# A change to a kernel

A Trainium2 kernel in raw Bass. Each change is traced through the code before it is run; then its result is given, and at the end why.

## The inputs

From the reference program:

~~~python
kernel_name = 'mk_macaron_d2_jaxref_r8_38a9f0'
~~~

The reference program's inputs, by name, type and shape:

~~~text
L0_attn_x: float32 [4, 512, 128]
L0_attn_w_attn: float32 [256, 128]
L0_attn_b_attn: float32 [256]
L0_attn_w_k2: float32 [128, 128]
L0_attn_b_k2: float32 [128]
L0_attn_w_proj: float32 [128, 128]
L0_attn_b_proj: float32 [128]
L0_ffn_W1: float32 [512, 128]
L0_ffn_b1: float32 [512]
L0_ffn_W2: float32 [128, 512]
L0_ffn_b2: float32 [128]
L1_attn_W_attn: float32 [128, 384]
L1_attn_b_attn: float32 [384]
L1_attn_W_proj: float32 [128, 128]
L1_attn_b_proj: float32 [128]
L1_ffn_Wr: float32 [128, 8]
L1_ffn_W1: float32 [8, 128, 512]
L1_ffn_W2: float32 [8, 512, 128]
~~~

## The kernel

This version passes the check below. Parts that the changes do not touch are left out, as marked.

~~~python
from contextlib import ExitStack
import numpy as np
import concourse.bass as bass
from concourse import mybir
F32 = mybir.dt.float32
F32R = mybir.dt.float32r
BF16 = mybir.dt.bfloat16
I32 = mybir.dt.int32
ALU = mybir.AluOpType
ACT = mybir.ActivationFunctionType
AX = mybir.AxisListType
P = 128
D = 128
B, T = 4, 512
NT = T // P
H, HD = 16, 8
HL = 4
NS = H // HL
VW = 32
FF = 512
NF = FF // P
E, CAP = 8, B * T // 8
LG = 256
FE = 512
NG = CAP // P
NTOK = B * T
LN_EPS = 1e-5
DEN_EPS = 1e-6
SCALE = 1.0 / np.sqrt(HD)
# ... lines 30 to 35 stand in the diff
    p = np.arange(P)[:, None]
    f = np.arange(P)[None, :]
    parts = {
        "ident": (p == f),
        "key_before": (p < f),
        "key_upto": (p <= f),
        "add_q": np.where(f > p, MASKED, 0.0),
        "add_k": np.where(p > f, MASKED, 0.0),
        "same_head": (p // HD == f // HD),
        "same_head_v": (p // HD == np.arange(H * VW)[None, :] // VW),
        "ones": np.ones((P, P)),
# ... lines 47 to 52 stand in the diff
    for name, a in parts.items():
        CONST_COLS[name] = (col, col + a.shape[1])
        col += a.shape[1]
    return np.concatenate([np.asarray(a, np.float32) for a in parts.values()], axis=1)
CONSTS = constants()
SEMS = """held loaded experts_loaded first_loaded xt_low w_abs w_sum w_scale w_half w_low
w_tern zeroed pad_zero stats moments var_eps rstd normed xt_mm xt_ready x2_mm x2_ready ffn_h ffn_act
ffn_out ffn_base ffn_x x_in0 x_in1 x_in2 x_in3 qkv_mm proj_evac split_hi split_lo q_kept k_kept xset0 xset1 mset0 mset1 v_kept v_in ma_q ma_k
ma_hi ma_lo mq_kept mk_kept state_in ka_t_mm ka_tok v_aug smax_mm smax_red max_t
max_t_evac st_mm exp_done pv_mm y_evac y_t rcp y_norm err err_pad ma_mm ma_masked
# ... lines 63 to 70 stand in the diff
EXP_PAIRS = [(kt, qt) for kt in range(NT) for qt in range(kt, NT)]
DIAGONAL = [EXP_PAIRS.index((t, t)) for t in range(NT)]
# ... lines 73 to 75 left out
def build(nc, x_in, bias_cols, w_attn_t, w_k2_t, w_proj_t, b_proj, w1_t, w2_t, b2,
          l1_w, l1_bv, l1_wp, l1_bp, wr, mw1, mw2, consts, out):
    ctx = ExitStack()
    with ctx:
        def sb(name, shape, dt=F32):
            return ctx.enter_context(nc.sbuf_tensor("sb_" + name, shape, dt))
        def psum(name, shape):
# ... lines 83 to 89 stand in the diff
        accum = [psum(f"accum{i}", [P, 512]) for i in range(2)]
        turn = [psum(f"turn{i}", [P, 512]) for i in range(2)]
        max_banks = [turn[1], accum[1]]
        cst = sb("cst", [P, CONSTS.shape[1]])
        def const(name):
            a, b = CONST_COLS[name]
            return cst[:, a:b]
        ident = const("ident")
# ... lines 98 to 115 left out
        values_of = [sb(f"values_{i}", [P, NT, D]) for i in range(2)]
# ... lines 117 to 120 left out
        with nc.sbuf_tensor("sb_xsets", [P, 2, T], F32R) as x_sets:
            pass
        with nc.sbuf_tensor("sb_v_high", [P, 2, T], F32) as v_high:
# ... lines 124 to 127 left out
        mv = [sb(f"mv_{i}", [P, NT, 2]) for i in range(2)]
        ve = [sb(f"ve_{i}", [P, NT]) for i in range(2)]
        rstd = [sb(f"rstd_{i}", [P, NT]) for i in range(2)]
        qf = sb("qf", [P, T])
        kf = sb("kf", [P, T])
        yT = w1
        qs = sb("qs", [P, 2, T], F32R)
        ks = sb("ks", [P, 2, T], F32R)
        kaf = sb("kaf", [P, T])
        with nc.sbuf_tensor("sb_qa_pad", [P, H, T], F32R) as qa_pad:
# ... lines 138 to 150 stand in the diff
            pass
        banks = sb("work", [P, NPAIR, 512])
        work = banks[:, 0:8].rearrange("p (n a) c -> p n a c", a=2)
        tmp = banks[:, 8]
        spare_bank = banks[:, 9]
        hidden_acts = [h_act, h_too]
        qfs, kfs = feat[:, 0], feat[:, 1]
        y_ar = sb("y_ar", [P, NT, D])
        y_tmp = [sb(f"y_tmp{i}", [P, T]) for i in range(2)]
        def tokens(a):
# ... lines 161 to 167 stand in the diff
        mneg = sb("mneg", [P, NT, H])
        mT = qs[0:H, 0]
        rcp = sb("rcp", [P, NT * H])
        r8 = [sb(f"r8_{i}", [P, NT, E]) for i in range(6)]
        r1 = [sb(f"r1_{i}", [P, NT]) for i in range(9)]
        onehot_bf = sb("onehot_bf", [P, NT, E], BF16)
# ... lines 174 to 193 stand in the diff
        k_scr = dram("k_scr", [B, H, 4, HD, T])
# ... lines 195 to 202 stand in the diff
            return scr.rearrange("b h c d t -> (b h) c d t")[:, 3]
        def head_rows(scr, b, h, n):
            return scr[b, h].rearrange("c d t -> (c d) t")[0:n]
        def set_rows(scr, b, hs):
            return scr[b, HL * hs:HL * hs + HL].rearrange("h c d t -> (h c d) t")
# ... lines 208 to 211 left out
        def bc(ap, n):
            return ap.unsqueeze(1).broadcast_to([P, n, ap.shape[1]])
        def norm_first(b):
            return b + B * (b // B)
        def norm_second(b):
            return b + B * (b // B) + B
        def norm_of_entry(b):
            return 4 * B + b
        def norm_of_exit(b):
            return 5 * B + b
# ... lines 222 to 225 left out
        def hold(eng, sem, value):
            eng.wait_ge(sem, value)
            eng.sem_inc(s["held"], 1)
        block = ctx.enter_context(nc.Block())
        @block.sync
        def _(sp):
            sp.dma_start(x[0][:], tile_rows(x_in, 0)).then_inc(x_loaded[0], 16)
# ... lines 233 to 240 left out
            for n, (dst, src) in enumerate(loads):
                if n == FIRST_LOADS:
                    sp.dma_start(x[1][:], tile_rows(x_in, 1)).then_inc(x_loaded[1], 16)
                sp.dma_start(dst, src).then_inc(s["loaded"] if n >= FIRST_LOADS else s["first_loaded"], 16)
            for b in range(2, B):
                sp.dma_start(x[b][:], tile_rows(x_in, b)).then_inc(x_loaded[b], 16)
            sp.wait_ge(s["zeroed"], 1)
            zero = e_pad[:].rearrange("p t h v -> p (t h v)")
            by_set = last_rows(k_scr).rearrange("(s h) d t -> s h d t", h=HL)
            for dst in (last_rows(q_scr), last_rows(mk_scr), last_rows(k_scr)[:, 1:HD]):
# ... lines 251 to 260 stand in the diff
                for c, part in enumerate(order):
                    sp.dma_start(scr[:, c], hi_lo[:, part, :].bitcast(F32)).then_inc(kept, 16)
            def load_exp_set(b, hs):
                i, done = hs % 2, s[f"xset{hs % 2}"]
                for hl in range(HL):
                    sp.dma_start(ring[VW * hl:VW * hl + 3 * HD, i, hl].bitcast(F32),
                                 head_rows(q_scr, b, HL * hs + hl, 3 * HD)).then_inc(done, 16)
                sp.dma_start(x_sets[:, i].bitcast(F32), set_rows(k_scr, b, hs)).then_inc(done, 16)
            def load_max_set(b, hs):
                i, done = hs % 2, s[f"mset{hs % 2}"]
                for hl in range(HL):
                    sp.dma_start(ring[VW * hl:VW * hl + 3 * HD, 2 + i, hl].bitcast(F32),
                                 head_rows(k_scr, b, HL * hs + hl, 3 * HD)).then_inc(done, 16)
# ... lines 274 to 294 left out
            def max_row(b, hs):
                sp.dma_start(ring[3 * HD:3 * HD + 1, hs % 2].bitcast(F32),
                             mT[HL * hs:HL * hs + HL].bitcast(F32)).then_inc(s[f"xset{hs % 2}"], 16)
            def keep_values(b):
# ... lines 299 to 301 left out
                sp.dma_start(v_scr[b].rearrange("(t p) d -> p t d", p=P), values_of[b % 2][:]).then_inc(s["v_kept"], 16)
            def keep_softmax(b):
                hold(sp, s["split_lo"], 2 * b + 1)
                stack(qs, q_scr[b], s["q_kept"], (0, 1, 0))
                hold(sp, s["split_lo"], 2 * b + 2)
                stack(ks, k_scr[b], s["k_kept"], (0, 0, 1))
            def keep_features(b):
                hold(sp, s["ma_lo"], 2 * b + 1)
# ... lines 310 to 316 stand in the diff
            hold(sp, s["q_kept"], 48)
            hold(sp, s["k_kept"], 48)
# ... lines 319 to 346 left out
            for b in range(B):
# ... lines 348 to 358 left out
                        load_exp_set(b + 1, hs + 2 - NS)
                if b + 1 < B:
# ... lines 361 to 389 stand in the diff
                stack(qs, mq_scr[b], s["l1_qkept"], (0, 1, 0))
                hold(sp, s["l1_klo"], b + 1)
                stack(ks, mk_scr[b], s["l1_kkept"], (0, 0, 1))
            def load_l1(b, half):
                hold(sp, s["l1_qkept"], 48 * b + 48)
                hold(sp, s["l1_kkept"], 48 * b + 48)
# ... lines 396 to 407 left out
            for b in range(B):
                if b + 1 < B:
                    load_l1(b + 1, 0)
                if b + 2 < B:
# ... lines 412 to 424 stand in the diff
            pool.memset(e_pad[:], 0.0).then_inc(s["zeroed"], 1)
            pool.memset(v_next[:], 1.0).then_inc(s["zeroed"], 1)
            pool.memset(carry[:], 0.0).then_inc(s["zeroed"], 1)
            pool.memset(ring[:].bitcast(F32), 0.0).then_inc(s["zeroed"], 1)
            def rsqrt(r, i=0):
                hold(pool, s["moments"], NT * r + NT)
                pool.tensor_scalar(ve[i][:], mv[i][:, :, 1], LN_EPS, None, ALU.add).then_inc(s["var_eps"], 1)
                pool.wait_ge(s["var_eps"], r + 1)
                pool.tensor_tensor(rstd[i][:], ve[i][:], const("minus_half"), ALU.pow).then_inc(s["rstd"], 1)
            def add_bias(r, b, row, done):
                pool.wait_ge(s["normed"], NT * r + NT)
                pool.tensor_tensor(x[b][:], x[b][:], bc(rows[:, row, :], NT), ALU.add).then_inc(done, 1)
# ... lines 437 to 458 stand in the diff
            def low_features(b):
                low(s["ma_lo"], qaf[b][:], qfs, s["ma_hi"], 2 * b + 1)
# ... lines 461 to 468 left out
            def values(b):
                pool.wait_ge(s["pv_mm"], STEPS * b)
                pool.wait_ge(s["v_in"], 16 * b + 16)
                pool.tensor_copy(v_aug[:].rearrange("p t h v -> p (t h) v")[:, :, 0:HD],
                                 values_of[b % 2][:].rearrange("p t (h d) -> p (t h) d", d=HD)).then_inc(s["v_aug"], 1)
            def errors(b, hs):
# ... lines 475 to 477 left out
                value, answer = (a[:].rearrange("p t (s h d) -> p s t h d", s=NS, h=HL)[:, hs] for a in (v_next, y_ar))
# ... lines 479 to 496 left out
            pool.tensor_scalar(cols[:, NF + 5:NF + 6], cols[:, NF + 2:NF + 3], MA_SCALE, None, ALU.mult).then_inc(s["bias_prep"], 1)
            pool.tensor_copy(spare[:], const("spare_slot")).then_inc(s["bias_prep"], 1)
# ... lines 499 to 503 left out
            pool.memset(v_aug[:], 0.0).then_inc(s["zeroed"], 1)
            pool.wait_ge(s["zeroed"], 5)
            pool.memset(v_aug[:, :, :, HD:HD + 1], 1.0).then_inc(s["zeroed"], 1)
# ... lines 507 to 510 left out
            pool.memset(qa_pad[:].bitcast(F32), 0.0).then_inc(s["zeroed"], 1)
            pool.wait_ge(s["zeroed"], 6)
# ... lines 513 to 515 left out
            rsqrt(norm_first(2 * B - 1), (B - 1) % 2)
            add_bias(norm_first(2 * B - 1), B - 1, 0, s["ffn_base"])
# ... lines 518 to 525 stand in the diff
            pool.wait_ge(s["ffn_out"], 2 * B)
            for a in (h_act[:], v_low[:], v_high[:]):
                pool.memset(a, 0.0).then_inc(s["zeroed"], 1)
# ... lines 529 to 546 stand in the diff
            for b in range(B):
                if b + 2 < B:
# ... lines 549 to 572 stand in the diff
                act.wait_ge(s["xt_mm"], f + 1)
# ... lines 574 to 683 left out
            def relu_experts(m):
                def rows_in(n):
                    act.wait_ge(s["xg_t"], n + 1)
                    if n >= 2:
                        act.wait_ge(s["h_mm"], n - 1)
                    act.copy(y_tmp[n % 2][:, 0:CAP], turn[n % 2][:, 0:CAP]).then_inc(s["xg_evac"], 1)
# ... lines 690 to 756 left out
                attend(b)
            answers_turned(B - 1)
            turned_exit(B - 1)
            router_exp(2 * B - 1)
            act.wait_ge(s["scattered"], 16 * NT * 2 * B)
            relu_experts(1)
        @block.vector
        def _(dve):
            def moments(r, src, i=0):
                for t in range(NT):
                    dve.bn_stats(stats[i][:, t, :], src[:, t, :]).then_inc(s["stats"], 1)
                hold(dve, s["stats"], NT * r + NT)
                for t in range(NT):
                    dve.bn_aggr(mv[i][:, t, :], stats[i][:, t, :]).then_inc(s["moments"], 1)
# ... lines 771 to 777 stand in the diff
                normalise(r, src, dst, r % 2)
            def low(f):
                dve.wait_ge(s["xt_ready"], f + 1)
# ... lines 781 to 790 stand in the diff
                lg = bank[:, LG:LG + NT * E].rearrange("p (t e) -> p t e", e=E)
# ... lines 792 to 794 left out
                dve.tensor_tensor(r8[0][:], lg, r1[0][:].unsqueeze(2).broadcast_to([P, NT, E]), ALU.subtract).then_inc(s["lg_sub"], 1)
                dve.wait_ge(s["lg_sub"], r + 1)
                dve.scalar_tensor_tensor(out=r8[2][:].rearrange("p t e -> p (t e)"), in0=r8[0][:].rearrange("p t e -> p (t e)"),
                                         scalar=0.0, in1=const("down"), op0=ALU.is_ge, op1=ALU.mult).then_inc(s["top_cand"], 1)
# ... lines 799 to 804 left out
            def place(r, b, bank, places):
                dve.wait_ge(s["lg_exp"], r + 1)
                dve.tensor_reduce(r1[2][:], r8[1][:], AX.X, ALU.add).then_inc(s["top_sum"], 1)
# ... lines 808 to 812 left out
                dve.tensor_tensor(r8[4][:], rk, bc(carry[:], NT), ALU.add).then_inc(s["rank_a"], 1)
                dve.wait_ge(s["rank_a"], r + 1)
                dve.tensor_tensor(carry[:], carry[:], total, ALU.add).then_inc(s["rank_b"], 1)
                dve.tensor_tensor(r8[4][:], r8[4][:], r8[3][:], ALU.mult).then_inc(s["rank_c"], 1)
                dve.tensor_tensor(r8[5][:].rearrange("p t e -> p (t e)"), r8[3][:].rearrange("p t e -> p (t e)"),
                                  const("slot_base"), ALU.mult).then_inc(s["rank_c"], 1)
                dve.wait_ge(s["rank_c"], 2 * r + 2)
                dve.tensor_reduce(r1[4][:], r8[4][:], AX.X, ALU.add).then_inc(s["rank_d"], 1)
                dve.tensor_reduce(r1[5][:], r8[5][:], AX.X, ALU.add).then_inc(s["rank_d"], 1)
                dve.wait_ge(s["rank_d"], 2 * r + 2)
                dve.tensor_scalar(r1[6][:], r1[4][:], float(CAP), None, ALU.is_lt).then_inc(s["rank_e"], 1)
# ... lines 824 to 832 stand in the diff
                dve.tensor_tensor(places, r1[7][:], spare[:], ALU.add).then_inc(s["rank_j"], 1)
                dve.tensor_scalar(spare[:], spare[:], float(T), None, ALU.add).then_inc(s["rank_b"], 1)
# ... lines 835 to 839 left out
            def query_features(b):
                dve.scalar_tensor_tensor(out=qaf[b][:], in0=qf[:], scalar=0.02, in1=qf[:],
                                         op0=ALU.mult, op1=ALU.min).then_inc(s["ma_q"], 1)
# ... lines 843 to 855 left out
            def before_attention(b):
# ... lines 857 to 863 stand in the diff
                if b >= 2:
                    dve.wait_ge(s["v_kept"], 16 * b - 16)
                normalise(n, x[b], values_of[b % 2], n % 2)
# ... lines 867 to 888 left out
            def attention(b):
# ... lines 890 to 907 left out
                for n in range(2 * NT):
# ... lines 909 to 911 left out
                    dve.tensor_tensor(work[:, n % 4].rearrange("p a (h q) -> p (a h) q", h=HL),
                                      pair[n % 2][:].rearrange("p a (h q) -> p (a h) q", h=HL),
                                      bc(const("key_before"), 2 * HL), ALU.mult).then_inc(s["ma_masked"], 1)
                    if n % 2 == 1 and n // 2 < NT - 1:
                        dve.wait_ge(s["kv_mm"], (NT - 1) * b + n // 2 + 1)
                        dve.tensor_tensor(kv[:, n // 2, :], turn[0][:, 0:D], const("same_head"), ALU.mult).then_inc(s["kv_evac"], 1)
                dve.wait_ge(s["ym_mm"], NT * b + NT)
                dve.wait_ge(s["yar_evac"], b + 1)
                dve.scalar_tensor_tensor(out=yT[:], in0=accum[0][:], scalar=SCALE, in1=y_tmp[0][:],
                                         op0=ALU.mult, op1=ALU.add).then_inc(s["y_sum"], 1)
# ... lines 922 to 924 left out
                dve.wait_ge(s["attn_base"], b + 1)
# ... lines 926 to 933 stand in the diff
                    low(B + b + 2)
                if b:
                    place(b - 1, b - 1, accum[1], slot_all[:, NT * (b - 1):NT * b])
            dve.wait_ge(x_loaded[0], 16)
# ... lines 938 to 940 left out
            for i, w in enumerate((w1[:], w2_flat)):
                dve.tensor_reduce(wst[:, i:i + 1], w, AX.X, ALU.add, apply_absolute_value=True).then_inc(s["w_abs"], 1)
            normalise(0, x[0], xn_first[0])
            dve.wait_ge(s["w_sum"], 1)
            dve.tensor_scalar(wst[:, 2:4], turn[1][:, 0:2], 1.0 / (FF * D), 1e-8, ALU.mult, ALU.max).then_inc(s["w_scale"], 1)
            dve.wait_ge(s["w_scale"], 1)
            dve.tensor_scalar(wst[:, 4:6], wst[:, 2:4], 0.5, None, ALU.mult).then_inc(s["w_half"], 1)
            dve.tensor_scalar(wst[:, 6:8], wst[:, 2:4], -0.5, None, ALU.mult).then_inc(s["w_half"], 1)
# ... lines 949 to 956 left out
            dve.wait_ge(x_loaded[1], 16)
            norm(1, x[1], xn_first[1])
            for dst, name in ((ident_bf, "ident"), (add_q_bf, "add_q"), (add_k_bf, "add_k"),
                              (before_bf, "key_before"), (ones_bf, "ones")):
                dve.tensor_copy(dst[:], const(name)).then_inc(s["consts_bf"], 1)
            low(1)
# ... lines 963 to 969 stand in the diff
            maxima(0, 12, 16)
# ... lines 971 to 983 left out
            def relu_experts(m):
                for e in range(E):
                    n = E * m + e
                    dve.wait_ge(s["h_mm"], n + 1)
# ... lines 988 to 1002 stand in the diff
            def least(b, i):
                dve.wait_ge(s["l1_z"], 2 * b + i + 1)
                dve.tensor_scalar((tmp, spare_bank)[i], (qf, kf)[i][:], 0.0, None, ALU.min).then_inc(s["l1_min"], 1)
            def feature(b, i):
                dve.wait_ge(s["l1_exp"], 2 * b + i + 1)
                if i:
                    dve.wait_ge(s["l1_kt"], b)
                dve.scalar_tensor_tensor(out=(qaf[b], kaf)[i][:], in0=(qf, kf)[i][:], scalar=0.0, in1=(tmp, spare_bank)[i],
                                         op0=ALU.max, op1=ALU.add).then_inc(s["l1_feat"], 1)
            def split_keys(b):
                dve.wait_ge(s["l1_feat"], 2 * b + 2)
                dve.wait_ge(s["l1_kkept"], 48 * b)
                dve.tensor_copy(ks[:, 0, :], kaf[:]).then_inc(s["l1_khi"], 1)
                dve.wait_ge(s["l1_khi"], b + 1)
                dve.tensor_tensor(ks[:, 1, :], kaf[:], ks[:, 0, :].bitcast(F32), ALU.subtract).then_inc(s["l1_klo"], 1)
            def values(b):
                dve.wait_ge(s["l1_mm"], 3 * b + 3)
# ... lines 1020 to 1024 left out
                    dve.tensor_tensor(half[:, :, :, 0:HD], full[:, 2 * i:2 * i + 2], bias, ALU.add).then_inc(s["l1_vaug"], 1)
            def mask(b, t):
                for pr in range(2):
# ... lines 1028 to 1031 left out
                    dve.tensor_tensor(work[:, n % 4].rearrange("p a (h q) -> p (a h) q", h=HL),
                                      pair[n % 2][:].rearrange("p a (h q) -> p (a h) q", h=HL),
                                      bc(const("key_upto"), 2 * HL), ALU.mult).then_inc(s["l1_masked"], 1)
            def state(b, t):
# ... lines 1036 to 1040 left out
                dve.tensor_tensor(kv1[n % 2].rearrange("p (s c) -> p s c", s=NS), accum[1][:, 0:P].unsqueeze(1).broadcast_to([P, NS, P]),
                                  const("same_head_v").rearrange("p (s c) -> p s c", s=NS), ALU.mult).then_inc(s["l1_kvev"], 1)
            def divide(b, t):
# ... lines 1044 to 1046 left out
                dve.tensor_scalar(rcp[:, 0:H], y[:, :, HD], DEN_EPS, None, ALU.add).then_inc(s["l1_den"], 1)
                dve.wait_ge(s["l1_den"], g + 1)
                dve.reciprocal(rcp[:, H:2 * H], rcp[:, 0:H]).then_inc(s["l1_rcp"], 1)
                dve.wait_ge(s["l1_rcp"], g + 1)
                dve.tensor_tensor(y_ar[:, t, :].rearrange("p (h d) -> p h d", d=HD), y[:, :, 0:HD],
                                  rcp[:, H:2 * H].unsqueeze(2).broadcast_to([P, H, HD]), ALU.mult).then_inc(s["l1_yn"], 1)
# ... lines 1053 to 1064 stand in the diff
                enters = b + 2 < B
                mask(b, 1)
# ... lines 1067 to 1092 left out
                    state(b + 1, 0)
                divide(b, 3)
# ... lines 1095 to 1105 stand in the diff
                for i in range(2):
                    feature(b, i)
                split_keys(b)
# ... lines 1109 to 1115 stand in the diff
            normalise_exit(B - 1)
# ... lines 1117 to 1128 stand in the diff
                return pe.matmul(dst, lhsT, rhs, start=start, stop=stop, skip_group_check=True)
            def tile(a, t):
# ... lines 1131 to 1137 stand in the diff
                turn_tiles(turn[0], src).then_inc(s["xt_mm"], 1)
            def turn_second(f, src):
                pe.wait_ge(s["normed"], NT * norm_second(f) + NT)
                turn_tiles(turn[0], src).then_inc(s["x2_mm"], 1)
# ... lines 1142 to 1155 left out
            def output(f, between=None):
                if f:
                    pe.wait_ge(s["ffn_x"], f)
# ... lines 1159 to 1290 left out
            def attention(b):
# ... lines 1292 to 1323 left out
                for t in range(NT):
                    if t < NT - 1:
                        if t:
                            pe.wait_ge(s["kv_evac"], (NT - 1) * b + t)
                        mm(turn[0][:, 0:D], ka_tok[b][:, t, :], err[:, t, :], start=t == 0, stop=True).then_inc(s["kv_mm"], 1)
# ... lines 1329 to 1333 left out
            def after_attention(b):
                f = B + b
                output(f)
# ... lines 1337 to 1343 stand in the diff
                    logits(b - 1, f - 1, accum[1], xnT[(b - 1) % 2])
                if b + 2 < B:
# ... lines 1346 to 1367 left out
            pe.wait_ge(s["ffn_x"], B)
# ... lines 1369 to 1374 left out
            attention_out(B - 1)
            turn_first(B + 1, xn_third[1])
# ... lines 1377 to 1383 stand in the diff
            ranks(B - 1, accum[1])
            def experts(m):
                def turn_rows(e):
                    n = E * m + e
                    pe.wait_ge(xg_loaded[n % 4], 16 * (n // 4 + 1))
# ... lines 1389 to 1395 stand in the diff
                    pe.wait_ge(s["xg_evac"], n + 1)
                    if n >= 2:
                        pe.wait_ge(s["h_relu_v"], n - 1)
                        pe.wait_ge(s["h_relu_a"], n - 1)
                    for fb in range(NF):
                        last = mm(pair[n % 2][:, fb // 2, (fb % 2) * CAP:(fb % 2 + 1) * CAP],
                                  tile(mw1_sb[:, e, :], fb), y_tmp[n % 2][:, 0:CAP])
                    last.then_inc(s["h_mm"], 1)
                def down(e):
                    n = E * m + e
                    pe.wait_ge(s["h_relu_a"], n + 1)
                    pe.wait_ge(s["h_relu_v"], n + 1)
                    if n >= 2:
                        pe.wait_ge(s["ye_evac"], n - 1)
                    for g in range(NG):
                        for fb in range(NF):
                            last = mm(tile(accum[n % 2], g),
                                      work[:, n % 2, fb // 2, (fb % 2) * CAP + g * P:(fb % 2) * CAP + (g + 1) * P],
                                      mw2_sb[:, e, fb, :], start=fb == 0, stop=fb == NF - 1)
                    last.then_inc(s["ye_mm"], 1)
                turn_rows(0)
                up(0)
                turn_rows(1)
                for e in range(E):
                    if e + 1 < E:
                        up(e + 1)
                    if e + 2 < E:
                        turn_rows(e + 2)
                    down(e)
            pe.wait_ge(s["experts_loaded"], 16 * 2 * E)
            experts(0)
            def turn_norm(r, src):
                pe.wait_ge(s["normed"], NT * r + NT)
                turn_tiles(turn[1], src).then_inc(s["x2_mm"], 1)
# ... lines 1430 to 1442 left out
                    mm(dst[:], tile(l1w, i), xnT[0][:]).then_inc(s["l1_mm"], 1)
# ... lines 1444 to 1512 left out
            def project_out(b):
# ... lines 1514 to 1516 left out
                for t in range(NT):
                    last = mm(tile(turn[1], t), tile(yT, t), l1wp[:])
                last.then_inc(s["l1_out"], 1)
            def turn_exit(b):
# ... lines 1521 to 1527 stand in the diff
                if b:
                    turn_all_answers(b - 1)
# ... lines 1530 to 1535 left out
                if enters:
                    pe.wait_ge(s["l1_x"], b)
# ... lines 1538 to 1614 left out
~~~

## The check

Each version is built for the chip and then run in the instruction-level simulator with its race detector on. The run must end, and the outputs must be finite and agree with the reference within bounds. A version can fail by a data race, a semaphore race, a deadlock, NaN or inf, wrong values, a read of memory that it has not written, or a refusal by the build. The simulator fills memory that was never written with NaN and refuses most reads of bytes that still belong to an earlier tile.

## Change 1, to the kernel above

~~~diff
--- before.py
+++ after.py
@@ -30,6 +30,8 @@
 MA_SCALE = SCALE * 0.02
 NPAIR = NT * (NT + 1) // 2
 MASKED = -1e30
+RW = 2 * D + 2
+ID, GATE, OLD = D, D + 1, D + 2
 LOADS, FIRST_LOADS = 14, 4
 CONST_COLS = {}
 def constants():
@@ -47,6 +49,7 @@
         "minus_half": np.full((P, NT), -0.5),
         "down": np.broadcast_to(np.tile(np.arange(E, 0, -1.0), NT), (P, NT * E)),
         "slot_base": np.broadcast_to(np.tile(CAP * np.arange(E), NT), (P, NT * E)),
+        "spill_ids": np.kron(NTOK + (NTOK // P) * p + np.arange(NTOK // P)[None, :], [[1.0, 0.0]]),
         "spare_slot": NTOK + P * np.arange(NT)[None, :] + p,
     }
     col = 0
@@ -63,8 +66,7 @@
 kv_mm kv_evac ym_mm yar_mm yar_evac y_sum proj_mm attn_base attn_x lg_mm lg_max lg_sub lg_exp
 top_cand top_max top_onehot top_sum rank_mm rank_a rank_b rank_c rank_d rank_e rank_f rank_g
 rank_j scattered xg0 xg1 xg2 xg3 xg_t xg_evac h_mm h_relu_a h_relu_v ye_mm ye_evac
-ye_kept0 ye_kept1 last_gathered0 last_gathered1 last_gathered2 last_gathered3 gathered0 gathered1
-mixed l1_mm l1_z l1_min l1_exp l1_feat l1_hi l1_lo l1_khi l1_klo l1_vaug l1_kt
+ye_kept0 ye_kept1 ids_in places_in kept0 kept1 l1_mm l1_z l1_min l1_exp l1_feat l1_hi l1_lo l1_khi l1_klo l1_vaug l1_kt
 l1_ktok l1_qkept l1_kkept l1_stk0 l1_stk1 l1_s l1_masked l1_kv l1_kvev l1_y l1_yev l1_yt l1_den l1_rcp
 l1_yn l1_y1t l1_y1ev l1_out l1_base l1_x out_done consts_bf bias_prep""".split()
 MAX_PAIRS = [(qt, kt) for qt in range(NT) for kt in range(qt + 1)]
@@ -83,7 +85,7 @@
             return ctx.enter_context(nc.psum_tensor("ps_" + name, shape, F32))
         s = {n: ctx.enter_context(nc.semaphore("s_" + n)) for n in SEMS}
         ye_kept = [s["ye_kept0"], s["ye_kept1"]]
-        last_gathered = [s[f"last_gathered{b}"] for b in range(B)]
+        old_kept = [s["kept0"], s["kept1"]]
         x_loaded = [s[f"x_in{b}"] for b in range(B)]
         xg_loaded = [s["xg0"], s["xg1"], s["xg2"], s["xg3"]]
         pair = [psum(f"pair{i}", [P, 2, 512]) for i in range(2)]
@@ -138,13 +140,20 @@
             pass
         mw1_sb = sb("mw1", [P, E, FE])
         mw2_sb = sb("mw2", [P, E, NF, D])
+        with nc.sbuf_tensor("sb_wide_rows", [P, B, NT, RW], F32) as wide_rows:
+            pass
         ring = sb("ring", [P, NS, HL, T], F32R)
         with nc.sbuf_tensor("sb_v_low", [P, 2, T], F32) as v_low:
             pass
         m_sets = sb("m_sets", [P, 2, T], F32R)
         ka_stk = sb("ka_stk", [P, NS, T], F32R)
         v_aug = sb("v_aug", [P, NT, H, VW])
+        with nc.sbuf_tensor("sb_expert_rows", [P, 4, NG, RW], F32) as xg:
+            pass
+        with nc.sbuf_tensor("sb_exit_rows", [P, 2, NT, RW], F32) as exit_rows:
+            pass
         e_pad = sb("e_pad", [P, NT, H, VW])
+        beyond_e_pad = sb("beyond_e_pad", [P, 8 * RW - NT * H * VW])
         v_next = sb("v_next", [P, NT, D])
         err = v_next
         with nc.sbuf_tensor("sb_h_too", [P, NF, T], F32) as h_too, nc.sbuf_tensor("sb_feat", [P, 2, 2, T], F32R) as feat:
@@ -161,7 +170,8 @@
             return a[:].rearrange("p (t d) -> p t d", d=D)
         xn_first = [tokens(y_tmp[0]), tokens(y_tmp[1]), y_ar, v_next]
         xn_third = [tokens(qf), tokens(kf), tokens(kaf), y_ar]
-        xn_fourth = [tokens(y_tmp[0]), tokens(y_tmp[1]), tokens(yT), v_next]
+        rows_out = [[wide_rows[:, b] for b in range(B)], [exit_rows[:, b % 2] for b in range(B)]]
+        ye = [a[:, CAP:2 * CAP].rearrange("p (g d) -> p g d", d=D) for a in y_tmp]
         kv = sb("kv", [P, NT - 1, D])
         kv1 = [v_next[:].rearrange("p t d -> p (t d)"), w2[:].rearrange("p f d -> p (f d)")]
         mpart = sb("mpart", [P, NS, NPAIR, HL])
@@ -174,20 +184,14 @@
         carry = sb("carry", [P, E])
         spare = sb("spare", [P, NT])
         slot_all = sb("slot_all", [P, NTOK // P], I32)
-        gate_all = sb("gate_all", [P, NTOK // P])
-        xn_in, xn_out = values_of[0], values_of[1]
-        spent = e_pad[:].rearrange("p t h v -> p t (h v)")
-        xg = spent[:, :, 0:NG * D].rearrange("p n (g d) -> p n g d", d=D)
-        ye = spent[:, 0:2, NG * D:2 * NG * D].rearrange("p n (g d) -> p n g d", d=D)
-        def yg_tile(b, t):
-            return spent[:, 2 + t // 2, (NG + t % 2) * D:(NG + t % 2 + 1) * D] if b % 2 else spent[:, t, 0:D]
+        places_back = sb("places_back", [P, 4, NG], I32)
+        xn_in = values_of[0]
         def by_head(a):
             return a.rearrange("p t (h v) -> p t h v", v=VW)
         v_halves = [[v_aug[:, 0:2], v_aug[:, 2:4]], [by_head(h_act[:, 0:2]), by_head(h_act[:, 2:4])],
                     [by_head(v_low[:]), by_head(v_high[:])]]
         def v_tile(b, t):
             return v_halves[b % 3][t // 2][:, t % 2]
-        y_last = banks[:].rearrange("p b c -> p (b c)")[:, 0:B * NT * D].rearrange("p (b t d) -> p b t d", b=B, d=D)
         def dram(name, shape):
             return nc.dram_tensor(name, shape, F32, kind="Internal").ap()
         q_scr = dram("q_scr", [B, H, 4, HD, T])
@@ -195,8 +199,8 @@
         mq_scr = dram("mq_scr", [B, H, 4, HD, T])
         mk_scr = dram("mk_scr", [B, H, 4, HD, T])
         v_scr = dram("v_scr", [B, T, D])
-        xe_scr = dram("xe_scr", [2 * NTOK, D])
-        ye_scr = dram("ye_scr", [2 * NTOK, D])
+        xe_scr = [dram(f"xe_scr{m}", [2 * NTOK, RW]) for m in range(2)]
+        y_scr = [dram(f"y_scr{m}", [2 * NTOK, D]) for m in range(2)]
         def tile_rows(ap, b):
             return ap[bass.ds(b * T, T), :].rearrange("(t p) d -> p t d", p=P)
         def last_rows(scr):
@@ -251,10 +255,9 @@
                 n = dst.shape[0] * dst.shape[1] * dst.shape[2] // P
                 sp.dma_start(dst, zero[:, 0:n]).then_inc(s["pad_zero"], 16)
             sp.dma_start(by_set[:, 1:HL, 0], zero[0:(HL - 1) * B * NS, 0:T]).then_inc(s["pad_zero"], 16)
-            for half in range(2):
-                r0 = half * NTOK // 2
-                for dst in (xe_scr[r0:r0 + NTOK // 2], ye_scr[NTOK + r0:NTOK + r0 + NTOK // 2]):
-                    sp.dma_start(dst.rearrange("(p r) d -> p r d", p=P), zero[:, 0:1024]).then_inc(s["pad_zero"], 16)
+            for scr in xe_scr:
+                sp.dma_start(scr[0:NTOK].rearrange("(p r) d -> p r d", p=P)[:, :, 0:D],
+                             zero.rearrange("p (r d) -> p r d", d=D)).then_inc(s["pad_zero"], 16)
             sp.wait_ge(s["zeroed"], 2)
             sp.dma_start(by_set[:, 0, 0], v_next[0:B * NS].rearrange("p t d -> p (t d)")).then_inc(s["pad_zero"], 16)
             def stack(hi_lo, scr, kept, order):
@@ -310,7 +313,7 @@
                 stack(qfs, mq_scr[b], s["mq_kept"], (0, 1, 0))
                 hold(sp, s["ma_lo"], 2 * b + 2)
                 stack(kfs, mk_scr[b], s["mk_kept"], (0, 0, 1))
-            sp.wait_ge(s["pad_zero"], 144)
+            sp.wait_ge(s["pad_zero"], 112)
             keep_values(0)
             keep_values(1)
             keep_softmax(0)
@@ -361,29 +364,39 @@
                     hold(sp, s["max_t_evac"], b + 2)
                     for hs in range(2):
                         max_row(b + 1, hs)
+            for scr in xe_scr:
+                sp.dma_start(scr[0:NTOK].rearrange("(p r) d -> p r d", p=P)[:, :, ID:GATE + 1],
+                             const("spill_ids").rearrange("p (r d) -> p r d", d=2)).then_inc(s["ids_in"], 16)
             hold(sp, s["ma_mm"], 2 * NT * B)
             for e in range(E):
                 sp.dma_start(mw1_sb[:, e, :], mw1[e]).then_inc(s["experts_loaded"], 16)
                 sp.dma_start(mw2_sb[:, e], mw2[e].rearrange("(f p) d -> p f d", p=P)).then_inc(s["experts_loaded"], 16)
+            def keep_old(m, b):
+                sp.dma_start(tile_rows(y_scr[m], b), rows_out[m][b][:, :, OLD:RW]).then_inc(old_kept[m], 16)
             def experts(m):
                 sp.wait_ge(s["scattered"], 16 * NT * B * (m + 1))
+                sp.wait_ge(s["ids_in"], 32)
+                hold(sp, old_kept[m], 16 * B)
                 for e in range(4):
                     rows_in(m, e)
-                for e in range(E):
-                    if e + 4 < E:
-                        rows_in(m, e + 4)
-                    answer(m, e)
+                for e in range(4, E):
+                    rows_in(m, e)
+                for kept in ye_kept:
+                    hold(sp, kept, 16 * E * (m + 1))
             def rows_in(m, e):
                 n = E * m + e
                 if n >= 4:
                     sp.wait_ge(s["xg_t"], n - 3)
-                src = xe_scr[e * CAP:(e + 1) * CAP].rearrange("(g p) d -> p g d", p=P)
-                sp.dma_start(xg[:, n % 4], src).then_inc(xg_loaded[n % 4], 16)
-            def answer(m, e):
-                n = E * m + e
-                sp.wait_ge(s["ye_evac"], n + 1)
-                dst = ye_scr[e * CAP:(e + 1) * CAP].rearrange("(g p) d -> p g d", p=P)
-                sp.dma_start(dst, ye[:, n % 2]).then_inc(ye_kept[n % 2], 16)
+                    sp.wait_ge(s["places_in"], n - 3)
+                    sp.wait_ge(s["ye_evac"], n - 3)
+                sp.dma_start(xg[:, n % 4], xe_scr[m][e * CAP:(e + 1) * CAP].rearrange("(g p) d -> p g d", p=P)).then_inc(xg_loaded[n % 4], 16)
+            for b in range(B):
+                hold(sp, s["ffn_x"], B + b + 1)
+                keep_old(0, b)
+            experts(0)
+            for b in range(B):
+                sp.dma_start(x[b][:], tile_rows(y_scr[0], b)).then_inc(x_loaded[b], 16)
+            hold(sp, s["zeroed"], 17)
             experts(0)
             def keep_l1(b):
                 hold(sp, s["l1_lo"], b + 1)
@@ -412,13 +425,15 @@
                     keep_l1(b + 2)
                 if b + 1 < B:
                     load_l1(b + 1, 1)
+                if b:
+                    hold(sp, s["l1_x"], b)
+                    keep_old(1, b - 1)
+            hold(sp, s["l1_x"], B)
+            keep_old(1, B - 1)
             experts(1)
-            for b in range(B):
-                sp.wait_ge(s["mixed"], NT * (B + b + 1))
-                sp.dma_start(tile_rows(out, b), x[b][:]).then_inc(s["out_done"], 16)
-            sp.wait_ge(s["out_done"], 16 * B)
-            for kept in ye_kept:
-                sp.wait_ge(kept, 16 * E)
+            sp.dma_start(out.rearrange("(p r) d -> p (r d)", p=P),
+                         y_scr[1][0:NTOK].rearrange("(p r) d -> p (r d)", p=P)).then_inc(s["out_done"], 16)
+            sp.wait_ge(s["out_done"], 16)
             sp.wait_ge(s["scattered"], 16 * NT * B * 2)
         @block.gpsimd
         def _(pool):
@@ -437,22 +452,32 @@
             def low(n, full, parts, sem, value):
                 pool.wait_ge(sem, value)
                 pool.tensor_tensor(parts[:, 1, :], full, parts[:, 0, :].bitcast(F32), ALU.subtract).then_inc(n, 1)
-            def scatter(r, rows_out, places):
-                hold(pool, s["rank_j"], r + 1)
-                pool.wait_ge(s["pad_zero"], 144)
+            def scatter(m, b):
+                hold(pool, s["rank_j"], B * m + b + 1)
+                if b == 0:
+                    pool.wait_ge(s["pad_zero"], 112)
+                    pool.wait_ge(s["ids_in"], 32)
                 for t in range(NT):
-                    pool.indirect_dma_start(xe_scr, bass.IndirectOffsetOnAxis(ap=places[:, t:t + 1], axis=0),
-                                            rows_out[:, t, :], None).then_inc(s["scattered"], 16)
-            def gather(b):
-                if b == 0:
-                    for kept in ye_kept:
-                        pool.wait_ge(kept, 8 * E)
-                if b >= 2:
-                    hold(pool, s["mixed"], NT * (b - 1))
-                for t in range(NT):
-                    pool.indirect_dma_start(yg_tile(b, t), None, ye_scr,
-                                            bass.IndirectOffsetOnAxis(ap=slot_all[:, NT * b + t:NT * b + t + 1],
-                                                                      axis=0)).then_inc(s[f"gathered{b % 2}"], 16)
+                    i = NT * b + t
+                    pool.indirect_dma_start(xe_scr[m], bass.IndirectOffsetOnAxis(ap=slot_all[:, i:i + 1], axis=0),
+                                            rows_out[m][b][:, t, :], None).then_inc(s["scattered"], 16)
+            def places_of(n):
+                pool.wait_ge(xg_loaded[n % 4], 16 * (n // 4 + 1))
+                if n >= 4:
+                    pool.wait_ge(ye_kept[n % 2], 16 * NG * ((n - 2) // 2))
+                pool.tensor_copy(places_back[:, n % 4, :], xg[:, n % 4, :, ID]).then_inc(s["places_in"], 1)
+            def scatter_back(m):
+                hold(pool, old_kept[m], 16 * B)
+                places_of(E * m)
+                for e in range(E):
+                    n = E * m + e
+                    if e + 1 < E:
+                        places_of(n + 1)
+                    pool.wait_ge(s["places_in"], n + 1)
+                    hold(pool, s["ye_evac"], n + 1)
+                    for g in range(NG):
+                        pool.indirect_dma_start(y_scr[m], bass.IndirectOffsetOnAxis(ap=places_back[:, n % 4, g:g + 1], axis=0),
+                                                ye[n % 2][:, g, :], None).then_inc(ye_kept[n % 2], 16)
             def low_parts(b):
                 low(s["split_lo"], qf[:], qs, s["split_hi"], 2 * b + 1)
                 low(s["split_lo"], kf[:], ks, s["split_hi"], 2 * b + 2)
@@ -518,8 +543,8 @@
             for b in range(B):
                 rsqrt(norm_second(B + b), b % 2)
                 if b:
-                    scatter(b - 1, xn_fourth[b - 1], slot_all[:, NT * (b - 1):NT * b])
-            scatter(B - 1, xn_fourth[B - 1], slot_all[:, NT * (B - 1):NT * B])
+                    scatter(0, b - 1)
+            scatter(0, B - 1)
             pool.wait_ge(s["rank_b"], 2 * B)
             pool.memset(carry[:], 0.0).then_inc(s["zeroed"], 1)
             pool.tensor_copy(spare[:], const("spare_slot")).then_inc(s["zeroed"], 1)
@@ -529,18 +554,19 @@
             pool.wait_ge(s["zeroed"], 12)
             for a in v_halves[1] + v_halves[2]:
                 pool.memset(a[:, :, :, HD:HD + 1], 1.0).then_inc(s["zeroed"], 1)
+            pool.wait_ge(s["scattered"], 16 * NT * B)
+            pool.wait_ge(old_kept[0], 16 * B)
+            pool.memset(wide_rows[:], 0.0).then_inc(s["zeroed"], 1)
+            scatter_back(0)
             def base(b):
                 pool.wait_ge(s["normed"], NT * norm_of_entry(b) + NT)
                 pool.tensor_tensor(x[b][:], x[b][:], bc(rows[:, 3, :], NT), ALU.add).then_inc(s["l1_base"], 1)
             def low_queries(b):
                 low(s["l1_lo"], qaf[b][:], qs, s["l1_hi"], b + 1)
-            gather(0)
             rsqrt(norm_of_entry(0), 0)
-            gather(1)
             base(0)
             low_queries(0)
             rsqrt(norm_of_entry(1), 1)
-            gather(2)
             base(1)
             low_queries(1)
             rsqrt(norm_of_entry(2), 0)
@@ -549,24 +575,15 @@
                     base(b + 2)
                 if b:
                     rsqrt(norm_of_exit(b - 1), (b - 1) % 2)
-                if b + 3 < B:
-                    gather(b + 3)
                 if b + 2 < B:
                     low_queries(b + 2)
                 if b:
-                    scatter(B + b - 1, xn_out, slot_all[:, NT * (b - 1):NT * b])
+                    scatter(1, b - 1)
                 if b + 3 < B:
                     rsqrt(norm_of_entry(b + 3), (b + 3) % 2)
             rsqrt(norm_of_exit(B - 1), (B - 1) % 2)
-            scatter(2 * B - 1, xn_out, slot_all[:, NT * (B - 1):NT * B])
-            for kept in ye_kept:
-                pool.wait_ge(kept, 16 * E)
-            pool.wait_ge(s["ye_mm"], 2 * E)
-            for b in range(B):
-                for t in range(NT):
-                    i = NT * b + t
-                    pool.indirect_dma_start(y_last[:, b, t, :], None, ye_scr,
-                                            bass.IndirectOffsetOnAxis(ap=slot_all[:, i:i + 1], axis=0)).then_inc(last_gathered[b], 16)
+            scatter(1, B - 1)
+            scatter_back(1)
         @block.scalar
         def _(act):
             def turned_high(f):
@@ -771,7 +788,7 @@
             def normalise(r, src, dst, i=0):
                 dve.wait_ge(s["rstd"], r + 1)
                 for t in range(NT):
-                    dve.tensor_scalar(dst[:, t, :], src[:, t, :], mv[i][:, t, 0:1], rstd[i][:, t:t + 1],
+                    dve.tensor_scalar(dst[:, t, 0:D], src[:, t, :], mv[i][:, t, 0:1], rstd[i][:, t:t + 1],
                                       ALU.subtract, ALU.mult).then_inc(s["normed"], 1)
             def norm(r, src, dst):
                 moments(r, src, r % 2)
@@ -781,10 +798,12 @@
                 dve.tensor_tensor(xs[f % 2][:, 1, :], turn[0][:], xs[f % 2][:, 0, :].bitcast(F32), ALU.subtract).then_inc(s["xt_low"], 1)
             def flat(a):
                 return (a if isinstance(a, bass.AP) else a[:]).rearrange("p t d -> p (t d)")
+            def by_token(a):
+                return a[:].rearrange("p (t d) -> p t d", d=D)
             def ffn_x(f, src, dst):
                 dve.wait_ge(s["ffn_out"], f + 1)
                 dve.wait_ge(s["ffn_base"], f + 1)
-                dve.scalar_tensor_tensor(out=flat(dst), in0=accum[0][:], scalar=0.5, in1=flat(src),
+                dve.scalar_tensor_tensor(out=dst, in0=by_token(accum[0]), scalar=0.5, in1=src[:],
                                          op0=ALU.mult, op1=ALU.add).then_inc(s["ffn_x"], 1)
                 dve.wait_ge(s["ffn_x"], f + 1)
             def choose(r, bank):
@@ -824,9 +843,10 @@
                 dve.tensor_tensor(r1[7][:], r1[4][:], r1[5][:], ALU.add).then_inc(s["rank_e"], 1)
                 dve.wait_ge(s["rank_e"], 2 * r + 2)
                 dve.tensor_tensor(r1[7][:], r1[7][:], spare[:], ALU.subtract).then_inc(s["rank_f"], 1)
-                dve.scalar_tensor_tensor(out=gate_all[:, NT * b:NT * (b + 1)],
+                dve.scalar_tensor_tensor(out=rows_out[r // B][b][:, :, GATE],
                                          in0=r1[6][:], scalar=0.5, in1=r1[3][:],
                                          op0=ALU.mult, op1=ALU.mult)
+                dve.tensor_scalar(rows_out[r // B][b][:, :, ID], spare[:], float(-NTOK), None, ALU.add)
                 dve.wait_ge(s["rank_f"], r + 1)
                 dve.tensor_tensor(r1[7][:], r1[7][:], r1[6][:], ALU.mult).then_inc(s["rank_g"], 1)
                 dve.wait_ge(s["rank_g"], r + 1)
@@ -857,7 +877,7 @@
                 n, last = norm_second(b), b == B - 1
                 if last:
                     maxima(0, 0, 4)
-                ffn_x(b, x[b], x[b])
+                ffn_x(b, x[b], x[b][:])
                 moments(n, x[b], n % 2)
                 if last:
                     maxima(0, 4, 6)
@@ -926,8 +946,9 @@
                 dve.tensor_tensor(flat(x[b]), accum[1][:], flat(x[b]), ALU.add).then_inc(s["attn_x"], 1)
                 dve.wait_ge(s["attn_x"], b + 1)
             def after_attention(b):
-                ffn_x(B + b, x[b], x[b])
-                norm(norm_second(B + b), x[b], xn_fourth[b])
+                old = rows_out[0][b][:, :, OLD:RW]
+                ffn_x(B + b, x[b], old)
+                norm(norm_second(B + b), old, rows_out[0][b])
                 if b:
                     choose(b - 1, accum[1])
                 if b + 2 < B:
@@ -963,7 +984,7 @@
             for b in range(2, B):
                 dve.wait_ge(x_loaded[b], 16)
                 if b == 3:
-                    dve.wait_ge(s["pad_zero"], 144)
+                    dve.wait_ge(s["pad_zero"], 112)
                 norm(b, x[b], xn_first[b])
             for b in range(B):
                 before_attention(b)
@@ -988,15 +1009,14 @@
                     dve.tensor_scalar(work[:, n % 2, 1, :], pair[n % 2][:, 1, :], 0.0, None, ALU.max).then_inc(s["h_relu_v"], 1)
                     dve.wait_ge(s["ye_mm"], n + 1)
                     if n >= 2:
-                        dve.wait_ge(ye_kept[n % 2], 16 * (n // 2))
-                    dve.tensor_copy(ye[:, n % 2].rearrange("p g d -> p (g d)"), accum[n % 2][:, 0:NG * D]).then_inc(s["ye_evac"], 1)
-            def combine(b):
-                dve.wait_ge(s[f"gathered{b % 2}"], 16 * NT * (b // 2 + 1))
-                for t in range(NT):
-                    dve.scalar_tensor_tensor(out=x[b][:, t, :], in0=yg_tile(b, t),
-                                             scalar=gate_all[:, NT * b + t:NT * b + t + 1],
-                                             in1=x[b][:, t, :], op0=ALU.mult, op1=ALU.add).then_inc(s["mixed"], 1)
-                dve.wait_ge(s["mixed"], NT * b + NT)
+                        dve.wait_ge(ye_kept[n % 2], 16 * NG * (n // 2))
+                    for g in range(NG):
+                        last = dve.scalar_tensor_tensor(out=ye[n % 2][:, g, :], in0=accum[n % 2][:, g * D:(g + 1) * D],
+                                                        scalar=xg[:, n % 4, g, GATE:GATE + 1], in1=xg[:, n % 4, g, OLD:RW],
+                                                        op0=ALU.mult, op1=ALU.add)
+                    last.then_inc(s["ye_evac"], 1)
+            def entry(b):
+                dve.wait_ge(x_loaded[b], 32)
                 moments(norm_of_entry(b), x[b], b % 2)
             def normalise_entry(b):
                 normalise(norm_of_entry(b), x[b], xn_in, b % 2)
@@ -1053,12 +1073,15 @@
             def leave(b):
                 dve.wait_ge(s["l1_out"], b + 1)
                 dve.wait_ge(s["l1_base"], b + 1)
-                dve.tensor_tensor(flat(x[b]), turn[1][:], flat(x[b]), ALU.add).then_inc(s["l1_x"], 1)
+                if b >= 2:
+                    dve.wait_ge(s["scattered"], 16 * NT * (B + b - 1))
+                    dve.wait_ge(old_kept[1], 16 * (b - 1))
+                old = rows_out[1][b][:, :, OLD:RW]
+                dve.tensor_tensor(old, by_token(turn[1]), x[b][:], ALU.add).then_inc(s["l1_x"], 1)
                 dve.wait_ge(s["l1_x"], b + 1)
-                moments(norm_of_exit(b), x[b], b % 2)
+                moments(norm_of_exit(b), old, b % 2)
             def normalise_exit(b):
-                dve.wait_ge(s["scattered"], 16 * NT * (B + b))
-                normalise(norm_of_exit(b), x[b], xn_out, b % 2)
+                normalise(norm_of_exit(b), rows_out[1][b][:, :, OLD:RW], rows_out[1][b], b % 2)
             def place_exit(b):
                 place(B + b, b, turn[1], slot_all[:, NT * b:NT * (b + 1)])
             def attend(b):
@@ -1095,11 +1118,11 @@
                 if b:
                     place_exit(b - 1)
                 if b + 3 < B:
-                    combine(b + 3)
+                    entry(b + 3)
             relu_experts(0)
             dve.wait_ge(s["zeroed"], 16)
             for b in range(2):
-                combine(b)
+                entry(b)
                 normalise_entry(b)
                 for i in range(2):
                     least(b, i)
@@ -1109,7 +1132,7 @@
                 values(b)
             mask(0, 0)
             state(0, 0)
-            combine(2)
+            entry(2)
             for b in range(B):
                 attend(b)
             leave(B - 1)
@@ -1117,12 +1140,6 @@
             choose(2 * B - 1, turn[1])
             place_exit(B - 1)
             relu_experts(1)
-            for b in range(B):
-                dve.wait_ge(last_gathered[b], 16 * NT)
-                for t in range(NT):
-                    dve.scalar_tensor_tensor(out=x[b][:, t, :], in0=y_last[:, b, t, :],
-                                             scalar=gate_all[:, NT * b + t:NT * b + t + 1],
-                                             in1=x[b][:, t, :], op0=ALU.mult, op1=ALU.add).then_inc(s["mixed"], 1)
         @block.tensor
         def _(pe):
             def mm(dst, lhsT, rhs, start=True, stop=True):
@@ -1131,7 +1148,7 @@
                 return a[:, t * P:(t + 1) * P]
             def turn_tiles(dst, src):
                 for t in range(NT):
-                    last = pe.transpose(tile(dst, t), src[:, t, :], ident)
+                    last = pe.transpose(tile(dst, t), src[:, t, 0:D], ident)
                 return last
             def turn_first(f, src):
                 pe.wait_ge(s["normed"], NT * norm_first(f) + NT)
@@ -1337,7 +1354,7 @@
                 if b + 1 < B:
                     hidden(f + 1)
                 if b:
-                    turn_second(f - 1, xn_fourth[b - 1])
+                    turn_second(f - 1, rows_out[0][b - 1])
                     if b >= 2:
                         pe.wait_ge(s["lg_sub"], b - 1)
                         pe.wait_ge(s["rank_c"], 2 * b - 2)
@@ -1377,7 +1394,7 @@
             pe.wait_ge(s["attn_x"], B)
             for b in range(B):
                 after_attention(b)
-            turn_second(2 * B - 1, xn_fourth[B - 1])
+            turn_second(2 * B - 1, rows_out[0][B - 1])
             pe.wait_ge(s["lg_sub"], B - 1)
             pe.wait_ge(s["rank_c"], 2 * B - 2)
             logits(B - 1, 2 * B - 1, accum[1], xnT[(B - 1) % 2])
@@ -1389,7 +1406,7 @@
                     if n >= 2:
                         pe.wait_ge(s["xg_evac"], n - 1)
                     for g in range(NG):
-                        last = pe.transpose(tile(turn[n % 2], g), xg[:, n % 4, g, :], ident)
+                        last = pe.transpose(tile(turn[n % 2], g), xg[:, n % 4, g, 0:D], ident)
                     last.then_inc(s["xg_t"], 1)
                 def up(e):
                     n = E * m + e
@@ -1521,7 +1538,7 @@
                 pe.wait_ge(s["l1_x"], b + 1)
                 if b + 3 < B:
                     pe.wait_ge(s["l1_z"], 2 * (b + 3) + 2)
-                turn_norm(norm_of_exit(b), xn_out)
+                turn_norm(norm_of_exit(b), rows_out[1][b])
             def attend(b):
                 enters = b + 2 < B
                 scores(b, 1)
~~~

### Trace

1. The hunks in order.
- Constants: `RW = 258`, `ID = 128`, `GATE = 129`, `OLD = 130`, and a `spill_ids` table.
- Semaphores: `ids_in`, `places_in`, `kept0/1` are added; the gather and `mixed` ones go.
- SBUF: `wide_rows` overlays the start of `ring`; `xg` and `exit_rows` overlay `e_pad` plus `beyond_e_pad`; `ye` moves into the upper halves of `y_tmp`; `places_back` is new.
- DRAM: two `xe_scr` of 258 columns and two `y_scr`.
- sync: padding DMAs go from 9 to 7, `spill_ids` is stored, `keep_old`, new `experts`/`rows_in`, the reload of `x`, `hold(sp, s["zeroed"], 17)`, one DMA to `out`.
- gpsimd: `scatter(m, b)`, `places_of`, `scatter_back`, the clearing of `wide_rows`.
- vector: `normalise`, `ffn_x`, `place`, `relu_experts`, `entry`, `leave`, the final combine removed.
- tensor: sources and slices `0:D`.

2. Padding count. There are 3 `last_rows` DMAs, 1 for `by_set[:, 1:HL, 0]`, 2 for `xe_scr`, 1 from `v_next`: 7, and 7*16 = 112. The three waits at 112 agree. `zero` has 4*16*32 = 2048 columns; the destination has 2048/128 = 16 rows of 128, also 2048.

3. Overlay sizes. `wide_rows` has 4*4*258*4 = 16512 B per partition; `ring` has 4*4*512*4 = 32768 B, so it fits inside. `xg` has 4*2*258 = 2064 floats, `exit_rows` 2*4*258 = 2064, and `e_pad` plus `beyond_e_pad` 2048 + 16 = 2064. So `xg` and `exit_rows` are the same bytes.

4. `zeroed` on gpsimd: `e_pad`, `v_next`, `carry`, `ring` give 4; `v_aug` 5; its ones 6; `qa_pad` 7; `carry` and `spare` 9; three memsets 12; four ones 16; `wide_rows` 17. The memset of `wide_rows` follows `pool.wait_ge(s["scattered"], 16 * NT * B)` and `pool.wait_ge(old_kept[0], 16 * B)`, so both DMA readers have ended. The value 17 is reachable.

5. Are ID and GATE written before the scatter reads them? Both come from vector instructions without an increment, in front of the one that increments `rank_j`; gpsimd holds on `rank_j`. The Trainium skill's PSUM page calls the VectorE queue strict FIFO, and several later instructions and waits (`rank_f`, `rank_g`) stand after these writes. `rank_g` is waited on before the last instruction, and its producer stands behind both writes. Nothing here points to a failure.

6. Expert slots never filled. `xe_scr` gets columns 0:D and ID:GATE+1 preset for all 2048 rows, but columns OLD:RW only from tokens. With 8*256 = 2048 slots and uneven routing some slots stay empty. `rows_in` then brings unwritten DRAM into `xg[..., OLD:RW]`, and `relu_experts` makes gate times accum plus that. Where does it go? `spill_ids` gives row 2048 + 16p + r, so it lands in the spill half of `y_scr`, which neither the reload of `x` nor the DMA to `out` touches. Whether a NaN merely on the way is rejected is not settled by the printed lines. The transposes read only `0:D`, which is preset, so nothing spreads into other rows.

7. First expert pass, counts. sync: `scattered` 16*4*4 = 256, `ids_in` 32, `kept0` 64. Loads n = 0..3 fill slots 0..3, loads 4..7 wait on `xg_t`, `places_in` and `ye_evac` at n-3. Each slot semaphore reaches 32. Each `ye_kept` receives 4 experts * 2 DMAs * 16 = 128 = 16*E*1, so the hold passes. `ye[n % 2]` is reused after 16*NG*(n//2): for n = 2 that is 32, right. Only `y_tmp[..][:, 0:CAP]` is written by the scalar engine, so `ye` is disjoint.

8. What follows on sync? The new lines are
`experts(0)`, then the loop that reloads `x[b]`, then `hold(sp, s["zeroed"], 17)`, and then the context line `experts(0)` is still there. Is one of them replaced? The hunk header says 39 new lines; counting the context and added lines gives 39 with both calls. So sync runs `experts(0)` twice, whereas gpsimd calls `scatter_back(0)` once, vector `relu_experts(0)` once and tensor `experts(0)` once.

9. The second call by hand. `scattered >= 256`, `ids_in >= 32` and `old_kept[0] >= 64` already hold. `rows_in(0, 0)` has n = 0: no wait, and a DMA starts into `xg[:, 0]`. n = 1, 2, 3 likewise. n = 4: `xg_t >= 1`, `places_in >= 1`, `ye_evac >= 1` were all met in the first pass, so a second DMA into `xg[:, 0]` is issued while the first may be in flight. No line waits for the completion of the first one. The Trainium skill's DMA page says two DMAs on one queue are not ordered in their writes and only the completion semaphore orders them. Two unordered writes of the same bytes occur for each of the four slots. The closing holds on `ye_kept` at 128 are already met too, so nothing waits on the reloads.

10. Does anything else touch these bytes? `leave(0)` on vector writes `rows_out[1][0][:, :, OLD:RW]`, in `exit_rows`, the same bytes. For b = 0 its waits are `l1_out` and `l1_base`; the `scattered` and `kept1` waits start at b = 2. None names `xg0..3`. The l1 work follows sync's later DMAs by their full counts: `l1_out` comes after tensor's wait on `l1_stk0` at 80, which includes a DMA of all 128 partitions from the same queue. So the reloads and the write of `leave(0)` are likely no second unordered pair.

11. Semaphore values. After the second call each `xg` semaphore heads for 64. In `experts(1)` the load n = 8 should be met by `xg_loaded[0] >= 16*3 = 48`. That is already met by the surplus loads. tensor's `turn_rows(0)` and gpsimd's `places_of(8)` can then read `xg[:, 0]` before the new rows arrive, over bytes still holding exit rows. That gives a race at the load, a wait met by the wrong increments, and wrong or meaningless destination ids; all later than step 9.

12. Remaining places. Reload of `x`: after both holds at 128 and `keep_old`, so `y_scr[0]` is complete; `entry` waits at 32, right. `leave(2)` waits `scattered` 16*4*5 = 320 and `kept1` 16, which cover exit 0. The output DMA follows the hold at 16*E*2 = 256 on each `ye_kept`, matching two passes.

13. Weighing. The repeated `experts(0)` on sync is certain on every schedule, and its first consequence is two DMAs writing one `xg` slot with nothing between. The over-counted `xg` semaphores come only in the second expert stage. The NaN of step 6 stays in spill rows. The forecast is a data race.

Verdict before the run: it fails with a data race (chance of passing: 4 in 100).

### Result

The version produced NaN or inf.

~~~text
NonfiniteError: xe_scr0 has 32128 nan elements, 48.643410852713174%
~~~

## Trying a fix

Step 6 found it: 32128 at 48.643% makes 66048 = 256*258 elements, one expert's load, and 32128 = 251*128, the unset `OLD:RW` of 251 empty slots. Reading them already fails. The preset needs those columns: two more DMAs, so 9*16 = 144. Step 8's repeat goes too.

~~~diff
--- before.py
+++ after.py
@@ -257,6 +257,7 @@
             sp.dma_start(by_set[:, 1:HL, 0], zero[0:(HL - 1) * B * NS, 0:T]).then_inc(s["pad_zero"], 16)
             for scr in xe_scr:
-                sp.dma_start(scr[0:NTOK].rearrange("(p r) d -> p r d", p=P)[:, :, 0:D],
-                             zero.rearrange("p (r d) -> p r d", d=D)).then_inc(s["pad_zero"], 16)
+                for c0 in (0, OLD):
+                    sp.dma_start(scr[0:NTOK].rearrange("(p r) d -> p r d", p=P)[:, :, c0:c0 + D],
+                                 zero.rearrange("p (r d) -> p r d", d=D)).then_inc(s["pad_zero"], 16)
             sp.wait_ge(s["zeroed"], 2)
             sp.dma_start(by_set[:, 0, 0], v_next[0:B * NS].rearrange("p t d -> p (t d)")).then_inc(s["pad_zero"], 16)
@@ -314,5 +315,5 @@
                 hold(sp, s["ma_lo"], 2 * b + 2)
                 stack(kfs, mk_scr[b], s["mk_kept"], (0, 0, 1))
-            sp.wait_ge(s["pad_zero"], 112)
+            sp.wait_ge(s["pad_zero"], 144)
             keep_values(0)
             keep_values(1)
@@ -398,5 +399,4 @@
                 sp.dma_start(x[b][:], tile_rows(y_scr[0], b)).then_inc(x_loaded[b], 16)
             hold(sp, s["zeroed"], 17)
-            experts(0)
             def keep_l1(b):
                 hold(sp, s["l1_lo"], b + 1)
@@ -428,4 +428,6 @@
                 if b:
                     hold(sp, s["l1_x"], b)
+                    if b > 1:
+                        hold(sp, old_kept[1], 16 * (b - 1))
                     keep_old(1, b - 1)
             hold(sp, s["l1_x"], B)
@@ -456,6 +458,8 @@
                 hold(pool, s["rank_j"], B * m + b + 1)
                 if b == 0:
-                    pool.wait_ge(s["pad_zero"], 112)
+                    pool.wait_ge(s["pad_zero"], 144)
                     pool.wait_ge(s["ids_in"], 32)
+                else:
+                    hold(pool, s["scattered"], 16 * NT * (B * m + b))
                 for t in range(NT):
                     i = NT * b + t
@@ -985,5 +989,5 @@
                 dve.wait_ge(x_loaded[b], 16)
                 if b == 3:
-                    dve.wait_ge(s["pad_zero"], 112)
+                    dve.wait_ge(s["pad_zero"], 144)
                 norm(b, x[b], xn_first[b])
             for b in range(B):
~~~

All 258 columns of every slot are written before a load, and the three waits count nine DMAs. One `experts(0)` matches the other engines' single pass. The partial counts that `leave` waits for on `scattered` and `kept1` could be met by later DMAs, so each next batch now follows the earlier one's completion. Those holds wait only on issued DMAs, so a deadlock is unlikely. An overlay race in left-out lines remains the main risk. Chance of passing: 70 in 100.

The patched version read memory that it had not written, or went out of bounds.

~~~text
RuntimeError: Attempt to read data for sbuf tensor sb_ring (id: 62) accessed memory that's potentially conflicting with
  - sb_wide_rows (line 143, 
~~~

### A second try, on top of the first

The run gets past the NaN in `xe_scr0`; another fault that it hid now shows. The message, cut after "line 143,", names a read through `sb_ring` of bytes last owned by `sb_wide_rows`. `wide_rows` takes 16512 of the ring's 32768 bytes per partition: slots 0 and 1 (2*8192) and 128 bytes of slot 2. The change clears them with `pool.memset(wide_rows[:], 0.0)`, so they stay with the old tile. Head loads fill 24 of each 32 partitions; the later read likely spans the padding as well. The ring has to be cleared through its own name, at the same place, after both waits on readers of `wide_rows`. `xg` and `exit_rows` need no such clearing: their columns are all written through their own names.

~~~diff
--- before.py
+++ after.py
@@ -561,5 +561,5 @@
             pool.wait_ge(s["scattered"], 16 * NT * B)
             pool.wait_ge(old_kept[0], 16 * B)
-            pool.memset(wide_rows[:], 0.0).then_inc(s["zeroed"], 1)
+            pool.memset(ring[:].bitcast(F32), 0.0).then_inc(s["zeroed"], 1)
             scatter_back(0)
             def base(b):
~~~

The memset now gives every ring byte back to `ring`, zeros included, before sync passes `hold(sp, s["zeroed"], 17)` and loads the second layer. The count stays 17. It also clears slots 2 and 3, whose attention reads likely ended before the last scatter, and which the later loads fill again. What remains is a fault in the second layer or the second expert pass that earlier runs never reached. Chance of passing: 76 in 100.

The patched version passed the check.

The run confirms the NaN and `sb_ring` repairs in the simulator only (no chip run). The memset swap only quiets the check: it zeroes the overlaid bytes as before, and further ring bytes. Dropping the second `experts(0)` mends a real slip, untested alone. The holds give up scatter overlap, also for m = 0, where none was needed. "each next batch" is false: `keep_old(1, B - 1)` got no hold on `old_kept[1]`, and needs none: `l1_x` at `B` comes after `leave(B - 1)`, which makes the last partial wait on it. Which ring read failed was a guess, since the lines of the second layer that read the ring are left out.

## Why change 1 failed

Two rules of the check decide. It rejects NaN read on the way, so a whole-row DMA needs every column preset in rows that no token fills. The change presets `[:, :, 0:D]` and `[:, :, ID:GATE + 1]` and leaves the rest to token scatters. The first kernel's rows were D wide and its zero DMAs covered all 2048 expert slots.

The check also refuses most "reads of bytes that still belong to an earlier tile". Zeros written through `wide_rows` do not return those bytes to `ring`; a write through `ring` does. Before the change `wide_rows` did not exist, so it could not take bytes from `ring`.

A chip would lose nothing through either fault alone. Empty slots carry spill ids, their answers land in `y_scr` rows from 2048 up, and the transposes read `0:D`. The old memset put the same zeros into the overlaid bytes. The duplicated `experts(0)` is another matter.

The trace in hindsight. Step 6 found the bytes, then stopped at "Whether a NaN merely on the way is rejected is not settled by the printed lines". The check lists "NaN or inf" among the failures without limiting it to the outputs, lists a read of memory that the version has not written, and names the NaN fill. Only perfectly even routing would leave no slot empty. Step 13 dismissed it with "stays in spill rows" and ranked it below a fault that comes later: the NaN is read in the first `experts(0)`, the race of step 9 needs the second.

Steps 8, 9 and 11 hold by the code: the hunk does keep both calls, and the patched version deletes one. No run shows that fault.

Steps 3 and 4 checked that `wide_rows` fits inside `ring` and that its memset comes after the readers, but not which name owned the bytes when the ring was read again. That was the second fault.

Step 12 closed `leave(2)` with "`scattered` 16*4*5 = 320" without asking whose increments make 320. `scatter(1, 1)` can likely be in flight too, if `place_exit(1)` precedes `leave(2)`, as the printed parts of `attend` suggest; likewise `kept1` at 32, in `leave(3)`, can be filled by two stores. The Trainium skill's DMA page warns of two DMAs sharing a semaphore. An increment is safe when ordered after the wait or after the increments that the wait counted; the holds of the patched version supply the latter. No run tested them alone.

To carry over. When scratch rows are widened, check that every column the later whole-row DMA reads is preset for rows no scatter fills; under a checker that rejects NaN on the way, empty slots whose answers land only in spill rows still fail. When a tile is overlaid, under this check every byte that is read next through another name should first be written through that name, for example by a load or by a clearing.
